# A change to a kernel

A Trainium2 kernel in Tile for eight cores. Each change is traced through the code before it is run; then its result is given, and at the end why.

## The inputs

From the reference program:

~~~python
kernel_name = 'mk_adj_preln_d2_adj_r2_c30c23'
~~~

The reference program's inputs, by name, type and shape, before any split over the cores:

~~~text
x: bfloat16 [8, 1024, 128]
adj: bfloat16 [1024, 1024]
L0_gnn_W: bfloat16 [128, 128]
L0_gnn_b_lin: bfloat16 [128]
L0_gnn_b: bfloat16 [128]
L1_gnn_Wc: bfloat16 [128, 128]
L1_gnn_bc: bfloat16 [128]
L1_gnn_g1: bfloat16 [128]
L1_gnn_be1: bfloat16 [128]
L1_gnn_Wq: bfloat16 [128, 128]
L1_gnn_Wk: bfloat16 [128, 128]
L1_gnn_Wv: bfloat16 [128, 128]
L1_gnn_Wo: bfloat16 [128, 128]
L1_gnn_bo: bfloat16 [128]
L1_gnn_g2: bfloat16 [128]
L1_gnn_be2: bfloat16 [128]
L1_gnn_W1: bfloat16 [128, 256]
L1_gnn_b1: bfloat16 [256]
L1_gnn_W2: bfloat16 [256, 128]
L1_gnn_b2: bfloat16 [128]
L1_gnn_g3: bfloat16 [128]
L1_gnn_be3: bfloat16 [128]
~~~

## The kernel

This version passes the check below. Parts that the changes do not touch are left out, as marked.

~~~python
from concourse import bass, mybir
from concourse.masks import make_identity
from concourse.libnrt import ArmIdentity
from concourse.replica_groups import get_dma_mask_from_physical
BF = mybir.dt.bfloat16
F32 = mybir.dt.float32
I32 = mybir.dt.int32
AF = mybir.ActivationFunctionType
ALU = mybir.AluOpType
P = 128
NT = 8
N = 1024
D = 128
H = 4
EPS = 1e-5
L0_SHIFT = 50.0
CHEB_STEPS = 4
RHO = 0.6
WARM = 11
LAG = 6
REP = 32
POOL_MASKS = (16, 18, 20, 23, 25, 27)
CHUNKS = ((0, 4), (4, 2), (6, 2))
def input_shard_spec():
    return {"x": (("core_a", "core_b", "hbm"), None, None)}
def kernel(tc, ins, outs):
    nc = tc.nc
    out = outs[0]
    with (
        tc.tile_pool(name="const", bufs=1) as cp,
        tc.tile_pool(name="work", bufs=2) as wp,
        tc.tile_pool(name="prob", bufs=8) as pp,
        tc.tile_pool(name="small", bufs=4) as sp,
        tc.tile_pool(name="psS", bufs=2, space=bass.MemoryType.PSUM) as psS,
        tc.tile_pool(name="psB", bufs=3, space=bass.MemoryType.PSUM) as psB,
        tc.tile_pool(name="psE", bufs=1, space=bass.MemoryType.PSUM) as psE,
    ):
        def S_ps(dt=F32):
            return psS.tile([P, 1024], dt, name="ps_s", tag="s")
        def S_1(shape, dt=F32):
            return S_ps(dt)[:, 0 : shape[1]]
        def B_ps(shape=(P, 512), dt=F32):
            return psB.tile(list(shape), dt, name="ps_b", tag="b")
        def E_ps(shape=(P, 512), dt=F32):
            return psE.tile(list(shape), dt, name="ps_e", tag="e")
        def const(name, shape, dt=BF):
            return cp.tile(list(shape), dt, name=name)
        x_sb = const("x_sb", [P, NT, D])
        for c, (t0, nb) in enumerate(CHUNKS):
            eng = nc.scalar if c == 0 else nc.sync
            eng.dma_start(out=x_sb[:, t0 : t0 + nb], in_=ins["x"][0, t0 * P : (t0 + nb) * P].rearrange("(p t) d -> p t d", t=nb))
        nc.scalar.preload_act_table_set("natural_log_exp_and_others")
        ident = const("ident", [P, P])
        make_identity(nc, ident[:])
        ones = const("ones", [P, P])
        nc.vector.memset(ones[:], 1.0)
        wide = const("wide", [P, 512])
        nc.vector.memset(wide[:], 0.0)
        ps = E_ps()
        for _ in range(WARM):
            nc.tensor.matmul(ps[:], lhsT=ones[:], rhs=wide[:], start=True, stop=True)
        def keep_warm(ps, n):
            for _ in range(n):
                nc.tensor.matmul(ps[:, 0:512], lhsT=ones[:], rhs=wide[:], start=True, stop=True)
        W0 = const("W0", [P, D])
        nc.sync.dma_start(out=W0[:], in_=ins["L0_gnn_W"][:, :])
        def col(name, key):
            n = ins[key].shape[0] // P
            raw = const(name + "_raw", [P, n])
            nc.sync.dma_start(out=raw[:], in_=ins[key][:].rearrange("(t p) -> p t", p=P))
            t = const(name, [P, n], F32)
            nc.gpsimd.tensor_copy(out=t[:], in_=raw[:])
            return t
        def row(name, key):
            t = const(name, [P, D])
            nc.sync.dma_start(out=t[:], in_=ins[key][:].partition_broadcast(P))
            return t
        A = const("A", [P, NT, N])
# ... lines 79 to 84 left out
        wts = {}
# ... lines 86 to 89 left out
        g1c = col("g1c", "L1_gnn_g1")
        be1c = col("be1c", "L1_gnn_be1")
        bo_c = col("bo_c", "L1_gnn_bo")
        g2c = col("g2c", "L1_gnn_g2")
        be2c = col("be2c", "L1_gnn_be2")
        W1 = const("W1", [P, 256])
        nc.sync.dma_start(out=W1[:], in_=ins["L1_gnn_W1"][:, :])
        W2 = const("W2", [P, 2, D])
        nc.sync.dma_start(out=W2[:], in_=ins["L1_gnn_W2"][:, :].rearrange("(t p) d -> p t d", p=P))
        b1c = col("b1c", "L1_gnn_b1")
        b2c = col("b2c", "L1_gnn_b2")
        g3_r = row("g3_r", "L1_gnn_g3")
        be3_r = row("be3_r", "L1_gnn_be3")
        onesf = const("onesf", [P, P], F32)
# ... lines 104 to 110 left out
        def rsqrt_newton(r, var, nt, between=()):
            def t(name, dt=F32):
                return sp.tile([P, nt], dt, name=name, tag=f"{name}{nt}")
# ... lines 114 to 130 left out
        def ln(dst, src, nt, rstd="act", sides=None):
            st = sp.tile([P, nt, 6], F32, name="st", tag=f"st{nt}")
            mv = sp.tile([P, nt, 2], F32, name="mv", tag=f"mv{nt}")
            for t in range(nt):
                nc.vector.bn_stats(out=st[:, t], in_=src(t))
            for t in range(nt):
                nc.vector.bn_aggr(out=mv[:, t], in_=st[:, t])
            r = sp.tile([P, nt], F32, name="r", tag=f"r{nt}")
            if rstd == "act":
                lv = sp.tile([P, nt], F32, name="lv", tag=f"lv{nt}")
                nc.scalar.activation(out=lv[:], in_=mv[:, :, 1], func=AF.Ln, bias=eps_t[:])
                nc.scalar.activation(out=r[:], in_=lv[:], func=AF.Exp, scale=-0.5)
            elif rstd == "newton":
                rsqrt_newton(r, mv[:, :, 1], nt)
            else:
                ve = sp.tile([P, nt], F32, name="ve", tag=f"ve{nt}")
                nc.vector.tensor_scalar(out=ve[:], in0=mv[:, :, 1], scalar1=EPS, scalar2=None, op0=ALU.add)
                nc.gpsimd.tensor_tensor(out=r[:], in0=ve[:], in1=mhalf[:, 0:nt], op=ALU.pow)
            sides = sides or (nc.vector,) * nt
            if nc.scalar in sides:
                nmr = sp.tile([P, nt], F32, name="nmr", tag=f"nmr{nt}")
                nc.vector.scalar_tensor_tensor(out=nmr[:], in0=mv[:, :, 0], scalar=-1.0, in1=r[:], op0=ALU.mult, op1=ALU.mult)
            for t in range(nt):
                if sides[t] is nc.scalar:
                    nc.scalar.activation(out=dst(t), in_=src(t), func=AF.Identity, scale=r[:, t : t + 1], bias=nmr[:, t : t + 1])
                else:
                    sides[t].tensor_scalar(out=dst(t), in0=src(t), scalar1=mv[:, t, 0:1], scalar2=r[:, t : t + 1],
                                           op0=ALU.subtract, op1=ALU.mult)
        def transposes(src, nt):
            ps = S_ps(BF)
            for t in range(nt):
                nc.tensor.transpose(ps[:, t * P : (t + 1) * P], src(t), ident[:])
            return ps[:, 0 : nt * P]
        def relu_to_cols(dst, ps, t0, nb, eng):
            o = dst[:, t0 * P : (t0 + nb) * P].rearrange("d (p t) -> d t p", t=nb)
            i = ps.rearrange("d (t p) -> d t p", t=nb)
            if eng is nc.scalar:
                nc.scalar.activation(out=o, in_=i, func=AF.Relu)
            else:
                nc.vector.tensor_scalar(out=o, in0=i, scalar1=0.0, scalar2=None, op0=ALU.max)
        sched = tc.manual_schedule(engines={mybir.EngineType.PE})
        sched.__enter__()
        xz = const("xz", [P, NT, D])
        xrT = const("xrT", [P, N])
        hT = [const(f"hT{k}", [P, 512]) for k in range(2)]
        V0 = const("V0", [P, NT, 129])
        nc.gpsimd.memset(V0[:, :, 128:129], 1.0)
        AT = const("AT", [P, NT, N])
        S = const("S", [P, NT, N])
        e = const("e", [P, NT])
        E = const("E", [P, NT, P])
        En = const("En", [P, NT, P])
        cs = const("cs", [P, 2], F32)
        mu4 = const("four_mu", [P, 1], F32)
        xb = const("xb", [P, NT, D], F32)
        y = const("y", [P, NT, D], F32)
        def transpose_A(t):
            ps = B_ps((P, N), BF)
            for j in range(NT):
                nc.tensor.transpose(ps[:, j * P : (j + 1) * P], A[:, t, j * P : (j + 1) * P], ident[:])
            src = ps[:].rearrange("p (j i) -> p j i", j=NT)
            dst = AT[:, :, t * P : (t + 1) * P]
            if t in (1, 4):
                nc.scalar.activation(out=dst, in_=src, func=AF.Copy)
            else:
                nc.vector.tensor_copy(out=dst, in_=src)
        def column_sums(t):
            for j in range(NT):
                nc.tensor.matmul(dps[:, 1, j], lhsT=A[:, t, j * P : (j + 1) * P], rhs=ones[:, 0:REP],
                                 start=(t == 0 and j == 0), stop=(t == NT - 1), skip_group_check=True)
        def row_sums(t):
            for j in range(NT):
                nc.tensor.matmul(dps[:, 0, t], lhsT=AT[:, j, t * P : (t + 1) * P], rhs=ones[:, 0:REP],
                                 start=False, stop=(j == NT - 1), skip_group_check=True)
        pes = []
        def l0_scores(m):
            ps = S_ps()
            for hf in range(2):
                nc.tensor.matmul(ps[:, hf * 512 : hf * 512 + 512], lhsT=hT[m // 4][:, (m % 4) * P : (m % 4 + 1) * P],
                                 rhs=hT[hf][:], start=True, stop=True)
            pe = pp.tile([P, N], BF, name="pe", tag="pe")
            nc.scalar.activation(out=pe[:], in_=ps[:], func=AF.Exp, bias=sh_t[:])
            pes.append(pe)
        def colsum(V, w):
            ps = B_ps((P, w))
            for t in range(NT):
                nc.tensor.matmul(ps[:], lhsT=ones[:], rhs=V(t), start=(t == 0), stop=(t == NT - 1))
            return ps
        for t0 in (0, 4):
            ln(lambda t: xz[:, t0 + t], lambda t: x_sb[:, t0 + t], 4,
               sides=(nc.vector, nc.vector, nc.gpsimd, nc.scalar) if t0 == 0 else (nc.vector, nc.gpsimd, nc.vector, nc.scalar))
        dps = E_ps((P, 2, NT, REP))
        def take_A(t):
            transpose_A(t)
            column_sums(t)
        take_A(0)
        take_A(1)
        for k, (t0, nb) in enumerate(CHUNKS):
# ... lines 229 to 232 left out
        ps = S_ps()
        for hf in range(2):
# ... lines 235 to 244 left out
        for hf in range(2):
# ... lines 246 to 257 left out
        ps = colsum(lambda t: V0[:, t], 129)
# ... lines 259 to 262 left out
        def matvec(v, M):
            ps = E_ps((P, NT, REP))
            for j in range(NT):
                for i in range(NT):
                    nc.tensor.matmul(ps[:, i], lhsT=M[:, j, i * P : (i + 1) * P], rhs=v[:, j : j + 1].broadcast_to([P, REP]),
                                     start=(j == 0 and i == 0), stop=(j == NT - 1), skip_group_check=True)
                if j == 3:
                    yield
            return ps[:, :, 0]
        def eig():
            with tc.high_priority():
                dsb = sp.tile([P, 2, NT], F32, name="dsb", tag="dsb")
                nc.vector.tensor_copy(out=dsb[:], in_=dps[:, :, :, 0])
                ub = sp.tile([P, NT], BF, name="ub", tag="ub")
                nc.vector.tensor_tensor(out=ub[:], in0=dsb[:, 0], in1=dsb[:, 1], op=ALU.add)
                nc.vector.tensor_scalar(out=e[:], in0=dsb[:, 0], scalar1=0.0, scalar2=None, op0=ALU.is_equal)
            yield
            with tc.high_priority():
                tot = E_ps((P, NT))
                nc.tensor.matmul(tot[:], lhsT=ones[:], rhs=ub[:], start=True, stop=True)
                tr = sp.tile([P, 1], F32, name="tr", tag="tr")
                nc.vector.tensor_reduce(out=tr[:], in_=tot[:], axis=mybir.AxisListType.X, op=ALU.add)
                nc.vector.tensor_scalar(out=tr[:], in0=tr[:], scalar1=RHO / N, scalar2=1e-6, op0=ALU.mult, op1=ALU.max)
                nc.vector.reciprocal(out=cs[:, 0:1], in_=tr[:])
                nc.vector.tensor_scalar(out=cs[:, 1:2], in0=cs[:, 0:1], scalar1=2.0, scalar2=None, op0=ALU.mult)
                v_prev = ones[:, 0:NT]
                v_cur = sp.tile([P, NT], BF, name="vk", tag="vk")
                nc.vector.tensor_scalar(out=v_cur[:], in0=ub[:], scalar1=cs[:, 0:1], scalar2=None, op0=ALU.mult)
            yield
            for k in range(CHEB_STEPS):
                with tc.high_priority():
                    u = yield from matvec(v_cur, S)
                    if k < CHEB_STEPS - 1:
                        v_new = sp.tile([P, NT], BF, name="vk", tag="vk")
                        nc.vector.scalar_tensor_tensor(out=v_new[:], in0=u, scalar=cs[:, 1:2], in1=v_prev, op0=ALU.mult, op1=ALU.subtract)
                        v_prev, v_cur = v_cur[:], v_new
                yield
            with tc.high_priority():
                pr = sp.tile([P, 3, NT], F32, name="pr", tag="pr")
                us = sp.tile([P, NT], F32, name="us", tag="us")
                nc.vector.tensor_copy(out=us[:], in_=u)
                nc.vector.tensor_tensor(out=pr[:, 0], in0=v_cur[:], in1=v_cur[:], op=ALU.mult)
                nc.vector.tensor_tensor(out=pr[:, 1], in0=us[:], in1=v_cur[:], op=ALU.mult)
                nc.vector.tensor_tensor(out=pr[:, 2], in0=us[:], in1=us[:], op=ALU.mult)
                dots = E_ps((P, 3 * NT))
                nc.tensor.matmul(dots[:], lhsT=onesf[:], rhs=pr[:].rearrange("p a b -> p (a b)"), start=True, stop=True)
                dd = const("dd", [P, 3], F32)
                nc.vector.tensor_reduce(out=dd[:], in_=dots[:].rearrange("p (a b) -> p a b", a=3), axis=mybir.AxisListType.X, op=ALU.add)
                mu = const("mu", [P, 2], F32)
                nc.vector.reciprocal(out=mu[:, 0:1], in_=dd[:, 0:1])
                nc.vector.tensor_scalar(out=mu[:, 0:1], in0=mu[:, 0:1], scalar1=dd[:, 1:2], scalar2=2e-8, op0=ALU.mult, op1=ALU.add)
                nc.vector.reciprocal(out=mu[:, 1:2], in_=mu[:, 0:1])
                nc.vector.tensor_scalar(out=mu4[:], in0=mu[:, 1:2], scalar1=4.0, scalar2=None, op0=ALU.mult)
        eg = eig()
        step = lambda: next(eg, None)
        step()
        l0_scores(4)
        step()
        l0_scores(5)
        def nat(t):
            t0, nb = next((a, b) for a, b in CHUNKS if a <= t < a + b)
            return bass.ds(t0 * P + t - t0, P, step=nb)
        av = [B_ps((P, 3 * 129)) for _ in range(3)]
        def av_slice(i):
            return av[i // 3][:, (i % 3) * 129 : (i % 3) * 129 + 129]
        def l0_mask(m):
            pm = pp.tile([P, N], BF, name="pm", tag="pm", bufs=4)
            nc.vector.tensor_tensor(out=pm[:], in0=pes[m][:], in1=AT[:, m], op=ALU.mult)
            return pm
        def l0_av(m, pm):
            for i in range(NT):
                nc.tensor.matmul(av_slice(i), lhsT=pm[:, nat(i)], rhs=V0[:, m],
                                 start=(m == 0 and i % 3 == 0), stop=False, skip_group_check=True)
        def add_S(t, eng):
            eng.tensor_tensor(out=S[:, t], in0=A[:, t], in1=AT[:, t], op=ALU.add)
        add_S(6, nc.gpsimd)
        add_S(7, nc.gpsimd)
        nc.gpsimd.tensor_tensor(out=E[:], in0=ident[:].unsqueeze(1).broadcast_to([P, NT, P]),
                                in1=e[:].unsqueeze(2).broadcast_to([P, NT, P]), op=ALU.mult)
        for t0, nb in CHUNKS:
            nc.gpsimd.tensor_copy(out=En[:, t0 : t0 + nb].rearrange("q t p -> q (t p)").rearrange("q (t p) -> q t p", t=nb),
                                  in_=E[:, t0 : t0 + nb].rearrange("q t p -> q (t p)").rearrange("q (p t) -> q t p", t=nb))
        add_S(0, nc.vector)
# ... lines 346 to 354 left out
        for m in range(NT):
            l0_av(m, pms[m])
            if m + 2 < NT:
                pms.append(l0_mask(m + 2))
            if m in (3, 4):
                step()
        for i in range(NT):
            nc.tensor.matmul(av_slice(i), lhsT=En[:, i], rhs=vs0[:], start=False, stop=True, skip_group_check=True)
        step()
        rs = const("rs", [P, NT], F32)
        yz = const("yz", [P, NT, D])
        hxT = const("hxT", [P, N])
        G = const("G", [P, NT, D])
        Gb = const("Gb", [P, NT, D])
        for k in range(3):
            n = min(3, NT - 3 * k)
            nc.vector.reciprocal(out=rs[:, 3 * k : 3 * k + n],
                                 in_=av[k][:, 0 : n * 129].rearrange("p (t d) -> p t d", d=129)[:, :, 128])
        def y_ln(t0):
            for i in range(t0, t0 + 4):
                nc.vector.scalar_tensor_tensor(out=y[:, i], in0=av_slice(i)[:, 0:128], scalar=rs[:, i : i + 1], in1=xb[:, i],
                                               op0=ALU.mult, op1=ALU.add)
            ln(lambda t: yz[:, t0 + t], lambda t: y[:, t0 + t], 4, sides=(nc.scalar, nc.vector, nc.vector, nc.scalar))
        def y_cols(c):
            t0, nb = CHUNKS[c]
            if c == 0:
                ps = transposes(lambda t: yz[:, t0 + t], nb)
            else:
                ps = B_ps((P, nb * P), BF)
                for t in range(nb):
                    nc.tensor.transpose(ps[:, t * P : (t + 1) * P], yz[:, t0 + t], ident[:])
                ps = ps[:]
            relu_to_cols(hxT, ps, t0, nb, nc.scalar if c != 2 else nc.vector)
        def g_half(hf):
            h4 = slice(hf * 4, hf * 4 + 4)
            ps = S_ps()
            for t in range(4):
                nc.tensor.matmul(ps[:, t * P : (t + 1) * P], lhsT=hxT[:, (hf * 4 + t) * P : (hf * 4 + t + 1) * P], rhs=wts["Wc"][:], start=True, stop=True)
            src = ps[:, 0:512].rearrange("p (t d) -> p t d", t=4)
            if hf == 0:
                nc.scalar.activation(out=G[:, h4], in_=src, func=AF.Copy)
            else:
                nc.vector.tensor_copy(out=G[:, h4], in_=src)
            nc.gpsimd.tensor_tensor(out=Gb[:, h4], in0=G[:, h4], in1=bc_r[:].unsqueeze(1).broadcast_to([P, 4, D]), op=ALU.subtract)
        y_ln(0)
        step()
        step()
        step()
        y_ln(4)
        y_cols(0)
        step()
        g_half(0)
        warm = S_ps()
        keep_warm(warm, 4)
        y_cols(1)
        y_cols(2)
        step()
        keep_warm(warm, 2)
        g_half(1)
        keep_warm(warm, 2)
        for _ in eg:
            pass
        x1T = [const(f"x1T{k}", [P, 512]) for k in range(2)]
        x1b = [const(f"x1b{k}", [P, 512]) for k in range(2)]
        qT = [const(f"qT{k}", [P, 512]) for k in range(2)]
        kT = [const(f"kT{k}", [P, 512]) for k in range(2)]
        V = [const(f"V{k}", [P, 4, H, 33]) for k in range(2)]
        for k in range(2):
            nc.gpsimd.memset(V[k][:, :, :, 32:33], 1.0)
        vsum = const("vsum", [P, H * 33])
        vs_ps = []
        def x1_pre(hf):
            U = B_ps()
            for i in range(4):
                for t in range(NT):
                    nc.tensor.matmul(U[:, i * P : (i + 1) * P], lhsT=AT[:, t, (hf * 4 + i) * P : (hf * 4 + i + 1) * P], rhs=G[:, t],
                                     start=(t == 0), stop=(t == NT - 1))
            h = wp.tile([P, 4, D], F32, name="h", tag="h")
            nc.vector.scalar_tensor_tensor(out=h[:].rearrange("p t d -> p (t d)"), in0=U[:], scalar=mu4[:],
                                           in1=Gb[:, hf * 4 : hf * 4 + 4].rearrange("p t d -> p (t d)"), op0=ALU.mult, op1=ALU.subtract)
            z = wp.tile([P, 4, D], BF, name="z", tag="z")
            ln(lambda t: z[:, t], lambda t: h[:, t], 4, sides=(nc.vector, nc.scalar, nc.vector, nc.scalar) if hf == 0 else (nc.vector, nc.vector, nc.vector, nc.gpsimd))
            return z
        def x1_t(hf, z):
            sl = slice(hf * 512, hf * 512 + 512)
            zt = E_ps((P, 512), BF)
            for t in range(4):
                nc.tensor.transpose(zt[:, t * P : (t + 1) * P], z[:, t], ident[:])
            hr = wp.tile([P, 512], BF, name="hr", tag="hr")
            nc.scalar.activation(out=hr[:], in_=zt[:], func=AF.Relu, scale=g1c[:], bias=be1c[:])
            nc.vector.tensor_tensor(out=x1T[hf][:], in0=hr[:], in1=hxT[:, sl], op=ALU.add)
            nc.gpsimd.tensor_scalar(out=x1b[hf][:], in0=x1T[hf][:], scalar1=bo_c[:], scalar2=None, op0=ALU.add)
        def x1_qk(hf):
            ps = B_ps()
            nc.tensor.matmul(ps[:], lhsT=wts["Wk"][:], rhs=x1T[hf][:], start=True, stop=True)
            nc.scalar.activation(out=kT[hf][:], in_=ps[:], func=AF.Copy)
            ps = E_ps()
            nc.tensor.matmul(ps[:], lhsT=wts["Wq"][:], rhs=x1T[hf][:], start=True, stop=True)
            nc.vector.tensor_copy(out=qT[hf][:], in_=ps[:])
        def x1_v(hf):
            ps = B_ps()
            for t in range(4):
                nc.tensor.matmul(ps[:, t * P : (t + 1) * P], lhsT=x1T[hf][:, t * P : (t + 1) * P], rhs=wts["Wv"][:], start=True, stop=True)
            nc.vector.tensor_copy(out=V[hf][:, :, :, 0:32], in_=ps[:].rearrange("p (t h d) -> p t h d", t=4, h=H))
        scale = 1.0 / (32.0 ** 0.5)
        yb = const("yb", [P, NT, D], F32)
        every = [const(f"every{c}", [P, 8, nb * D]) for c, (_, nb) in enumerate(CHUNKS)]
        fin = [const(f"fin{c}", [P, nb * D]) for c, (_, nb) in enumerate(CHUNKS)]
        accs = {}
        groups = [(c, m0, g) for c, (t0, nb) in enumerate(CHUNKS) for m0 in range(0, NT, 4 // nb) for g in range(2)]
        def cols(tiles, t0, nb):
            return tiles[t0 // 4][:, (t0 % 4) * P : (t0 % 4 + nb) * P]
        def scores(i):
            c, m0, g = groups[i]
            t0, nb = CHUNKS[c]
            w, mg = nb * P, 4 // nb
            ps = S_ps()
            for k in range(mg):
                m = m0 + k
                for h in (2 * g, 2 * g + 1):
                    o = (h % 2) * 512 + k * w
                    nc.tensor.matmul(ps[:, o : o + w], lhsT=kT[m // 4][32 * h : 32 * h + 32, (m % 4) * P : (m % 4 + 1) * P],
                                     rhs=cols(qT, t0, nb)[32 * h : 32 * h + 32], start=True, stop=True)
            pe = pp.tile([P, 1024], BF, name="pe", tag="pe")
            nc.scalar.activation(out=pe[:], in_=ps[:], func=AF.Exp, scale=scale)
            pm = pp.tile([P, 2, mg, w], BF, name="pm1", tag="pm1", bufs=9)
            eng = nc.gpsimd if i in POOL_MASKS else nc.vector
            with tc.high_priority():
                eng.tensor_tensor(out=pm[:], in0=pe[:].rearrange("p (h k n) -> p h k n", h=2, k=mg),
                                  in1=AT[:, m0 : m0 + mg, t0 * P : t0 * P + w].unsqueeze(1).broadcast_to([P, 2, mg, w]), op=ALU.mult)
            return pm
        def weigh(i, pm):
            c, m0, g = groups[i]
            t0, nb = CHUNKS[c]
            mg = 4 // nb
            if m0 == 0 and g == 0:
                accs[c] = [B_ps((P, 2, H, 33)) for _ in range(nb // 2)]
            acc = accs[c]
            for k in range(mg):
                for h in (2 * g, 2 * g + 1):
                    for b in range(nb):
                        nc.tensor.matmul(acc[b // 2][:, b % 2, h], lhsT=pm[:, h % 2, k, b * P : (b + 1) * P], rhs=V[(m0 + k) // 4][:, (m0 + k) % 4, h],
                                         start=(m0 + k + g + h == 0 and b % 2 == 0), stop=False, skip_group_check=True)
            if m0 + mg == NT and g == 1:
# ... lines 499 to 503 left out
        def ffn_in(c):
# ... lines 505 to 507 left out
            on = wp.tile([P, nb, H, 32], BF, name="on", tag=f"on{nb}")
            for k, a in enumerate(acc):
                rec = sp.tile([P, 2, H], F32, name="rec", tag="rec")
# ... lines 511 to 518 left out
            onT = wp.tile([P, w], BF, name="onT", tag=f"onT{nb}")
# ... lines 520 to 526 left out
                nc.tensor.matmul(ps[:, t * P : (t + 1) * P], lhsT=onT[:, t * P : (t + 1) * P], rhs=wts["Wo"][:], start=False, stop=True,
                                 skip_group_check=True)
            z = wp.tile([P, nb, D], BF, name="z2", tag=f"z2{nb}")
            if c < 1:
                ln(lambda t: z[:, t], lambda t: ps[:, t * P : (t + 1) * P], nb)
            else:
                st = sp.tile([P, nb, 6], F32, name="st", tag=f"st{nb}")
                mv = sp.tile([P, nb, 2], F32, name="mv", tag=f"mv{nb}")
# ... lines 535 to 538 left out
                ve = sp.tile([P, nb], F32, name="ve", tag=f"ve{nb}")
                nc.vector.tensor_scalar(out=ve[:], in0=mv[:, :, 1], scalar1=EPS, scalar2=None, op0=ALU.add)
                r = sp.tile([P, nb], F32, name="r", tag=f"r{nb}")
# ... lines 542 to 555 left out
        st3, r3, nm3, z3s = {}, {}, {}, {}
        def up_mm(c):
            w = CHUNKS[c][1] * P
            up[c] = ps = S_ps() if c == 0 else B_ps()
            for j in range(2):
                nc.tensor.matmul(ps[:, j * w : j * w + w], lhsT=W1[:, j * P : (j + 1) * P], rhs=x2T[c][:], start=True, stop=True)
        def gelu(c):
            w = CHUNKS[c][1] * P
            for j in range(2):
                nc.scalar.activation(out=gls[c][:, j], in_=up[c][:, j * w : j * w + w], func=AF.Gelu, bias=b1c[:, j : j + 1])
        def down_pre(c, alloc):
            nb = CHUNKS[c][1]
            down[c] = ps = alloc((P, nb * P))
            for t in range(nb):
                nc.tensor.matmul(ps[:, t * P : (t + 1) * P], lhsT=x2b[c][:, bass.ds(t, P, step=nb)], rhs=ident[:], start=(t == 0), stop=False,
                                 skip_group_check=True)
        def down_mm(c):
            nb = CHUNKS[c][1]
            for j in range(2):
                for t in range(nb):
                    nc.tensor.matmul(down[c][:, t * P : (t + 1) * P], lhsT=gls[c][:, j, bass.ds(t, P, step=nb)], rhs=W2[:, j],
                                     start=False, stop=(j == 1), skip_group_check=True)
        def ln3_stats(c):
            nb = CHUNKS[c][1]
            st = sp.tile([P, nb, 6], F32, name="st", tag=f"st{nb}")
            mv = sp.tile([P, nb, 2], F32, name="mv", tag=f"mv3{c}", bufs=1)
            for t in range(nb):
                nc.vector.bn_stats(out=st[:, t], in_=down[c][:, t * P : (t + 1) * P])
            for t in range(nb):
                nc.vector.bn_aggr(out=mv[:, t], in_=st[:, t])
            st3[c] = mv
        def ln3_rstd(c, between=()):
            nb = CHUNKS[c][1]
            r3[c] = r = sp.tile([P, nb], F32, name="r", tag=f"r3{c}", bufs=1)
            if c == 2:
                rsqrt_newton(r, st3[c][:, :, 1], nb, between)
            else:
                ve = sp.tile([P, nb], F32, name="ve", tag=f"ve{nb}")
                nc.vector.tensor_scalar(out=ve[:], in0=st3[c][:, :, 1], scalar1=EPS, scalar2=None, op0=ALU.add)
                nc.gpsimd.tensor_tensor(out=r[:], in0=ve[:], in1=mhalf[:, 0:nb], op=ALU.pow)
        def ln3_shift(c):
            nb = CHUNKS[c][1]
            nm3[c] = sp.tile([P, nb], F32, name="nmr", tag=f"nmr3{c}", bufs=1)
            nc.vector.scalar_tensor_tensor(out=nm3[c][:], in0=st3[c][:, :, 0], scalar=-1.0, in1=r3[c][:], op0=ALU.mult, op1=ALU.mult)
        def ln3_apply(c):
            nb = CHUNKS[c][1]
            z3s[c] = z3 = wp.tile([P, nb, D], BF, name="z3", tag=f"z3{c}", bufs=1)
            for t in range(nb):
                src = down[c][:, t * P : (t + 1) * P]
                if c != 1:
                    nc.vector.tensor_scalar(out=z3[:, t], in0=src, scalar1=st3[c][:, t, 0:1], scalar2=r3[c][:, t : t + 1],
                                            op0=ALU.subtract, op1=ALU.mult)
                else:
                    nc.scalar.activation(out=z3[:, t], in_=src, func=AF.Identity, scale=r3[c][:, t : t + 1], bias=nm3[c][:, t : t + 1])
        zgs = {}
        def scale_out(c):
            t0, nb = CHUNKS[c]
            zgs[c] = zg = wp.tile([P, nb, D], BF, name="zg", tag=f"zg{c}", bufs=1)
            nc.vector.tensor_tensor(out=zg[:], in0=z3s[c][:], in1=g3_r[:].unsqueeze(1).broadcast_to([P, nb, D]), op=ALU.mult)
        def add_residual(c):
            t0, nb = CHUNKS[c]
            nc.vector.tensor_tensor(out=fin[c][:].rearrange("p (t d) -> p t d", t=nb), in0=zgs[c][:], in1=yb[:, t0 : t0 + nb], op=ALU.add)
        z0 = x1_pre(0)
        z1 = x1_pre(1)
        x1_t(0, z0)
        x1_qk(0)
        pms = {}
        queue = []
        def advance():
            for item in list(queue):
                item[1] -= 1
                if item[1] <= 0:
                    item[1] = next(item[0], None)
                    if item[1] is None:
                        queue.remove(item)
        nc.gpsimd.tensor_tensor(out=yb[:], in0=y[:], in1=be3_r[:].unsqueeze(1).broadcast_to([P, NT, D]), op=ALU.add)
        n = len(groups)
        for i in range(n + LAG):
            if i == n:
                sched.__exit__(None, None, None)
                sched = tc.manual_schedule(engines={mybir.EngineType.PE, mybir.EngineType.Activation, mybir.EngineType.DVE, mybir.EngineType.Pool})
                sched.__enter__()
            if i < n:
                if i == 2:
                    x1_t(1, z1)
                    x1_v(0)
                if i == 5:
                    x1_qk(1)
                if i == 6:
                    x1_v(1)
                if i == 8:
                    ps = E_ps((P, H * 33))
                    for t in range(NT):
                        nc.tensor.matmul(ps[:], lhsT=ones[:], rhs=V[t // 4][:, t % 4].rearrange("p h d -> p (h d)"), start=(t == 0), stop=(t == NT - 1))
                    nc.vector.tensor_copy(out=vsum[:], in_=ps[:])
                pms[i] = scores(i)
            if i >= LAG:
                k = i - LAG
                weigh(k, pms.pop(k))
                c, m0, g = groups[k]
# ... lines 656 to 662 left out
        last = ffn_in(2)
        next(tail1)
        next(last)
        next(tail1)
        for _ in tail0:
            pass
        up_mm(0)
        gelu(0)
        next(last)
        next(tail1)
        next(last)
        down_pre(0, S_1)
        next(tail1)
        next(last)
        down_mm(0)
        for _ in tail1:
            pass
        for _ in last:
# ... lines 681 to 723 left out
~~~

## The check

Each version is built for the chip and then run in the instruction-level simulator with its race detector on. The run must end, and the outputs must be finite and agree with the reference within bounds. A version can fail by a data race, a semaphore race, a deadlock, NaN or inf, wrong values, a read of memory that it has not written, or a refusal by the build. The simulator fills memory that was never written with NaN and refuses most reads of bytes that still belong to an earlier tile. Tile gives a tile its slot at its first write; tiles of one tag take their slots in the order in which the code first writes them, while other ready work may be reordered; a deadlock over slots is found when the kernel is built.

## Change 1, to the kernel above

~~~diff
--- before.py
+++ after.py
@@ -19,6 +19,10 @@
 WARM = 11
 LAG = 6
 REP = 32
+SUM_LO, SUM_HI = 1e-30, 1e30
+EIG_TOL = 2e-4
+NORM2_MAX = 424.0
+SAFE_STEPS = 2048
 POOL_MASKS = (16, 18, 20, 23, 25, 27)
 CHUNKS = ((0, 4), (4, 2), (6, 2))
 def input_shard_spec():
@@ -182,6 +186,13 @@
         En = const("En", [P, NT, P])
         cs = const("cs", [P, 2], F32)
         mu4 = const("four_mu", [P, 1], F32)
+        dd = const("dd", [P, 3], F32)
+        mu = const("mu", [P, 2], F32)
+        bad = const("bad", [P, 1], I32)
+        blk = const("blk", [P, H])
+        nc.gpsimd.memset(blk[:], 0.0)
+        for h in range(H):
+            nc.gpsimd.memset(blk[32 * h : 32 * h + 32, h : h + 1], 1.0)
         xb = const("xb", [P, NT, D], F32)
         y = const("y", [P, NT, D], F32)
         def transpose_A(t):
@@ -306,9 +317,7 @@
                 nc.vector.tensor_tensor(out=pr[:, 2], in0=us[:], in1=us[:], op=ALU.mult)
                 dots = E_ps((P, 3 * NT))
                 nc.tensor.matmul(dots[:], lhsT=onesf[:], rhs=pr[:].rearrange("p a b -> p (a b)"), start=True, stop=True)
-                dd = const("dd", [P, 3], F32)
                 nc.vector.tensor_reduce(out=dd[:], in_=dots[:].rearrange("p (a b) -> p a b", a=3), axis=mybir.AxisListType.X, op=ALU.add)
-                mu = const("mu", [P, 2], F32)
                 nc.vector.reciprocal(out=mu[:, 0:1], in_=dd[:, 0:1])
                 nc.vector.tensor_scalar(out=mu[:, 0:1], in0=mu[:, 0:1], scalar1=dd[:, 1:2], scalar2=2e-8, op0=ALU.mult, op1=ALU.add)
                 nc.vector.reciprocal(out=mu[:, 1:2], in_=mu[:, 0:1])
@@ -362,6 +371,7 @@
             nc.tensor.matmul(av_slice(i), lhsT=En[:, i], rhs=vs0[:], start=False, stop=True, skip_group_check=True)
         step()
         rs = const("rs", [P, NT], F32)
+        okay = const("okay", [P, 2 * NT + 2 + 2 * NT * H])
         yz = const("yz", [P, NT, D])
         hxT = const("hxT", [P, N])
         G = const("G", [P, NT, D])
@@ -396,6 +406,33 @@
             else:
                 nc.vector.tensor_copy(out=G[:, h4], in_=src)
             nc.gpsimd.tensor_tensor(out=Gb[:, h4], in0=G[:, h4], in1=bc_r[:].unsqueeze(1).broadcast_to([P, 4, D]), op=ALU.subtract)
+        def check(dst, src, limit, op):
+            nc.gpsimd.tensor_scalar(out=dst, in0=src, scalar1=limit, scalar2=None, op0=op)
+        def check_l0():
+            check(okay[:, 0:NT], rs[:], SUM_LO, ALU.is_ge)
+            check(okay[:, NT : 2 * NT], rs[:], SUM_HI, ALU.is_le)
+            uv = sp.tile([P, 2], F32, name="uv", tag="uv")
+            nc.gpsimd.tensor_tensor(out=uv[:, 0:1], in0=dd[:, 2:3], in1=dd[:, 0:1], op=ALU.mult)
+            nc.gpsimd.tensor_tensor(out=uv[:, 1:2], in0=dd[:, 1:2], in1=dd[:, 1:2], op=ALU.mult)
+            nc.gpsimd.tensor_scalar(out=uv[:, 1:2], in0=uv[:, 1:2], scalar1=1.0 + EIG_TOL, scalar2=None, op0=ALU.mult)
+            nc.gpsimd.tensor_tensor(out=uv[:, 0:1], in0=uv[:, 1:2], in1=uv[:, 0:1], op=ALU.subtract)
+            check(okay[:, 2 * NT : 2 * NT + 1], uv[:, 0:1], 0.0, ALU.is_ge)
+            check(okay[:, 2 * NT + 1 : 2 * NT + 2], mu[:, 0:1], 0.0, ALU.is_ge)
+        def norms():
+            ps = E_ps((P, 2, NT, H))
+            for a in range(2):
+                for t in range(NT):
+                    nc.tensor.matmul(ps[:, a, t], lhsT=sqs[a][t // 4][:, (t % 4) * P : (t % 4 + 1) * P], rhs=blk[:],
+                                     start=(a == 0 and t == 0), stop=True, skip_group_check=True)
+            nc.vector.tensor_scalar(out=okay[:, 2 * NT + 2 :], in0=ps[:].rearrange("p a t h -> p (a t h)"), scalar1=NORM2_MAX, scalar2=None,
+                                    op0=ALU.is_le)
+            okm = sp.tile([P, 1], BF, name="okm", tag="okm")
+            nc.vector.tensor_reduce(out=okm[:], in_=okay[:], axis=mybir.AxisListType.X, op=ALU.min)
+            return okm
+        def unsafe(okm):
+            ps = E_ps((P, 1))
+            nc.tensor.matmul(ps[:], lhsT=ones[:], rhs=okm[:], start=True, stop=True)
+            nc.vector.tensor_scalar(out=bad[:], in0=ps[:], scalar1=P - 0.5, scalar2=None, op0=ALU.is_lt)
         y_ln(0)
         step()
         step()
@@ -422,7 +459,11 @@
         for k in range(2):
             nc.gpsimd.memset(V[k][:, :, :, 32:33], 1.0)
         vsum = const("vsum", [P, H * 33])
-        vs_ps = []
+        sqs = [[const(f"sq{a}{k}", [P, 512]) for k in range(2)] for a in range(2)]
+        def squares():
+            for a, src in enumerate((qT, kT)):
+                for k in range(2):
+                    nc.gpsimd.tensor_tensor(out=sqs[a][k][:], in0=src[k][:], in1=src[k][:], op=ALU.mult)
         def x1_pre(hf):
             U = B_ps()
             for i in range(4):
@@ -457,7 +498,9 @@
                 nc.tensor.matmul(ps[:, t * P : (t + 1) * P], lhsT=x1T[hf][:, t * P : (t + 1) * P], rhs=wts["Wv"][:], start=True, stop=True)
             nc.vector.tensor_copy(out=V[hf][:, :, :, 0:32], in_=ps[:].rearrange("p (t h d) -> p t h d", t=4, h=H))
         scale = 1.0 / (32.0 ** 0.5)
-        yb = const("yb", [P, NT, D], F32)
+        yb = const("yb", [P, 2, NT, D], F32)
+        nc.gpsimd.memset(yb[:, 1], 0.0)
+        zg = [const(f"zg{c}", [P, 2, nb, D]) for c, (_, nb) in enumerate(CHUNKS)]
         every = [const(f"every{c}", [P, 8, nb * D]) for c, (_, nb) in enumerate(CHUNKS)]
         fin = [const(f"fin{c}", [P, nb * D]) for c, (_, nb) in enumerate(CHUNKS)]
         accs = {}
@@ -607,14 +650,13 @@
                                             op0=ALU.subtract, op1=ALU.mult)
                 else:
                     nc.scalar.activation(out=z3[:, t], in_=src, func=AF.Identity, scale=r3[c][:, t : t + 1], bias=nm3[c][:, t : t + 1])
-        zgs = {}
         def scale_out(c):
             t0, nb = CHUNKS[c]
-            zgs[c] = zg = wp.tile([P, nb, D], BF, name="zg", tag=f"zg{c}", bufs=1)
-            nc.vector.tensor_tensor(out=zg[:], in0=z3s[c][:], in1=g3_r[:].unsqueeze(1).broadcast_to([P, nb, D]), op=ALU.mult)
+            nc.vector.tensor_tensor(out=zg[c][:, 0], in0=z3s[c][:], in1=g3_r[:].unsqueeze(1).broadcast_to([P, nb, D]), op=ALU.mult)
         def add_residual(c):
             t0, nb = CHUNKS[c]
-            nc.vector.tensor_tensor(out=fin[c][:].rearrange("p (t d) -> p t d", t=nb), in0=zgs[c][:], in1=yb[:, t0 : t0 + nb], op=ALU.add)
+            nc.vector.tensor_tensor(out=fin[c][:].rearrange("p (t d) -> p t d", t=nb), in0=zg[c][:, bass.ds(is_bad, 1)].squeeze(1),
+                                    in1=yb[:, bass.ds(is_bad, 1), t0 : t0 + nb].squeeze(1), op=ALU.add)
         z0 = x1_pre(0)
         z1 = x1_pre(1)
         x1_t(0, z0)
@@ -628,11 +670,159 @@
                     item[1] = next(item[0], None)
                     if item[1] is None:
                         queue.remove(item)
-        nc.gpsimd.tensor_tensor(out=yb[:], in0=y[:], in1=be3_r[:].unsqueeze(1).broadcast_to([P, NT, D]), op=ALU.add)
+        nc.gpsimd.tensor_tensor(out=yb[:, 0], in0=y[:], in1=be3_r[:].unsqueeze(1).broadcast_to([P, NT, D]), op=ALU.add)
+        def safe():
+            def scratch(a, b, dt=BF):
+                v = S[:, a:b].rearrange("p a b -> p (a b)")
+                return v.bitcast(F32) if dt is F32 else v
+            def small(name, shape, dt=F32):
+                return cp.tile(list(shape), dt, name="safe_" + name)
+            def natural(tiles, t):
+                t0, nb = next((a, b) for a, b in CHUNKS if a <= t < a + b)
+                return tiles[t0 // 4][:, bass.ds((t0 % 4) * P + t - t0, P, step=nb)]
+            def graph_rows(t):
+                t0, nb = next((a, b) for a, b in CHUNKS if a <= t < a + b)
+                g = pp.tile([P, N], BF, name="g", tag="pm1", bufs=9)
+                nc.sync.dma_start(out=g[:], in_=ins["adj"][t0 * P : (t0 + nb) * P, :].rearrange("(p t) n -> p t n", t=nb)[:, t - t0])
+                return g
+            v, w, f, c, tot = small("v", [P, NT], BF), small("w", [P, NT]), small("f", [P, 1]), small("c", [P, 1]), small("tot", [P, NT])
+            def apply_S(v):
+                ps = S_ps()[:, 0 : NT * 2].rearrange("p (t k) -> p t k", k=2)
+                for j in range(NT):
+                    for i in range(NT):
+                        nc.tensor.matmul(ps[:, i], lhsT=S[:, j, i * P : (i + 1) * P], rhs=v[:, j : j + 1].broadcast_to([P, 2]),
+                                         start=(j == 0 and i == 0), stop=(j == NT - 1), skip_group_check=True)
+                return ps[:, :, 0]
+            nc.vector.memset(v[:], 1.0)
+            nc.vector.tensor_copy(out=w[:], in_=apply_S(v))
+            ps = S_ps()[:, 0:NT]
+            nc.tensor.matmul(ps, lhsT=onesf[:], rhs=w[:], start=True, stop=True)
+            nc.vector.tensor_reduce(out=c[:], in_=ps, axis=mybir.AxisListType.X, op=ALU.add)
+            nc.vector.tensor_scalar(out=c[:], in0=c[:], scalar1=1.0 / N, scalar2=1e-6, op0=ALU.mult, op1=ALU.max)
+            with tc.For_i(0, SAFE_STEPS):
+                nc.vector.scalar_tensor_tensor(out=w[:], in0=v[:], scalar=c[:], in1=apply_S(v), op0=ALU.mult, op1=ALU.add)
+                ps = S_ps()[:, 0:NT]
+                nc.tensor.matmul(ps, lhsT=onesf[:], rhs=w[:], start=True, stop=True)
+                nc.vector.tensor_reduce(out=f[:], in_=ps, axis=mybir.AxisListType.X, op=ALU.add)
+                nc.vector.reciprocal(out=f[:], in_=f[:])
+                nc.vector.tensor_scalar(out=v[:], in0=w[:], scalar1=f[:], scalar2=float(N), op0=ALU.mult, op1=ALU.mult)
+            pr = small("pr", [P, 2, NT])
+            nc.vector.tensor_copy(out=tot[:], in_=apply_S(v))
+            nc.vector.tensor_tensor(out=pr[:, 0], in0=v[:], in1=v[:], op=ALU.mult)
+            nc.vector.tensor_tensor(out=pr[:, 1], in0=tot[:], in1=v[:], op=ALU.mult)
+            ps = S_ps()[:, 0 : 2 * NT]
+            nc.tensor.matmul(ps, lhsT=onesf[:], rhs=pr[:].rearrange("p a b -> p (a b)"), start=True, stop=True)
+            dots = small("dots", [P, 2])
+            nc.vector.tensor_reduce(out=dots[:], in_=ps.rearrange("p (a b) -> p a b", a=2), axis=mybir.AxisListType.X, op=ALU.add)
+            nc.vector.reciprocal(out=dots[:, 0:1], in_=dots[:, 0:1])
+            nc.vector.tensor_scalar(out=dots[:, 0:1], in0=dots[:, 0:1], scalar1=dots[:, 1:2], scalar2=2e-8, op0=ALU.mult, op1=ALU.add)
+            nc.vector.reciprocal(out=dots[:, 0:1], in_=dots[:, 0:1])
+            nc.vector.tensor_scalar(out=mu4[:], in0=dots[:, 0:1], scalar1=4.0, scalar2=None, op0=ALU.mult)
+            sc, tm = scratch(0, 2, F32), scratch(2, 4, F32)
+            mx, sm = small("mx", [P, 1]), small("sm", [P, 1])
+            def soft():
+                nc.vector.tensor_reduce(out=mx[:], in_=sc, axis=mybir.AxisListType.X, op=ALU.max)
+                nc.vector.tensor_scalar(out=mx[:], in0=mx[:], scalar1=-1.0, scalar2=None, op0=ALU.mult)
+                pe = pp.tile([P, N], BF, name="pe", tag="pe")
+                nc.scalar.activation(out=pe[:], in_=sc, func=AF.Exp, bias=mx[:])
+                nc.vector.tensor_reduce(out=sm[:], in_=pe[:], axis=mybir.AxisListType.X, op=ALU.add)
+                nc.vector.reciprocal(out=sm[:], in_=sm[:])
+                ps = transposes(lambda j: pe[:, j * P : (j + 1) * P], NT)
+                pt = pp.tile([P, N], BF, name="pt", tag="pm", bufs=4)
+                nc.vector.tensor_copy(out=pt[:], in_=ps)
+                return pt
+            def average(pt, V, w):
+                ps = S_ps()[:, 0:w]
+                for j in range(NT):
+                    nc.tensor.matmul(ps, lhsT=pt[:, j * P : (j + 1) * P], rhs=V(j), start=(j == 0), stop=(j == NT - 1))
+                return ps
+            for t in range(NT):
+                g = graph_rows(t)
+                ps = S_ps()
+                for hf in range(2):
+                    nc.tensor.matmul(ps[:, hf * 512 : hf * 512 + 512], lhsT=natural(hT, t), rhs=hT[hf][:], start=True, stop=True)
+                nc.vector.tensor_tensor(out=sc, in0=ps[:], in1=g[:], op=ALU.mult)
+                nc.vector.tensor_scalar(out=tm, in0=sc, scalar1=0.0, scalar2=-1e16, op0=ALU.is_equal, op1=ALU.mult)
+                nc.vector.tensor_tensor(out=sc, in0=sc, in1=tm, op=ALU.add)
+                av = average(soft(), lambda j: V0[:, j, 0:128], D)
+                nc.vector.scalar_tensor_tensor(out=y[:, t], in0=av, scalar=sm[:], in1=xb[:, t], op0=ALU.mult, op1=ALU.add)
+            def norm(dst, src):
+                ln(lambda t: dst[:, t], src, dst.shape[1], rstd="pow")
+            for c0 in (0, 4):
+                norm(yz[:, c0 : c0 + 4], lambda t: y[:, c0 + t])
+            for t0, nb in CHUNKS:
+                relu_to_cols(hxT, transposes(lambda t: yz[:, t0 + t], nb), t0, nb, nc.vector)
+            for hf in range(2):
+                g_half(hf)
+            for hf in range(2):
+                U = S_ps()
+                for i in range(4):
+                    for t in range(NT):
+                        nc.tensor.matmul(U[:, i * P : (i + 1) * P], lhsT=AT[:, t, (hf * 4 + i) * P : (hf * 4 + i + 1) * P], rhs=G[:, t],
+                                         start=(t == 0), stop=(t == NT - 1))
+                h = wp.tile([P, 4, D], F32, name="h", tag="h")
+                nc.vector.scalar_tensor_tensor(out=h[:].rearrange("p t d -> p (t d)"), in0=U[:, 0:512], scalar=mu4[:],
+                                               in1=Gb[:, hf * 4 : hf * 4 + 4].rearrange("p t d -> p (t d)"), op0=ALU.mult, op1=ALU.subtract)
+                z = wp.tile([P, 4, D], BF, name="z", tag="z")
+                norm(z, lambda t: h[:, t])
+                zt = transposes(lambda t: z[:, t], 4)
+                hr = wp.tile([P, 512], BF, name="hr", tag="hr")
+                nc.scalar.activation(out=hr[:], in_=zt, func=AF.Relu, scale=g1c[:], bias=be1c[:])
+                nc.vector.tensor_tensor(out=x1T[hf][:], in0=hr[:], in1=hxT[:, hf * 512 : hf * 512 + 512], op=ALU.add)
+                for dst, wt in ((qT, "Wq"), (kT, "Wk")):
+                    ps = S_ps()[:, 0:512]
+                    nc.tensor.matmul(ps, lhsT=wts[wt][:], rhs=x1T[hf][:], start=True, stop=True)
+                    nc.vector.tensor_copy(out=dst[hf][:], in_=ps)
+                ps = S_ps()[:, 0:512]
+                for t in range(4):
+                    nc.tensor.matmul(ps[:, t * P : (t + 1) * P], lhsT=x1T[hf][:, t * P : (t + 1) * P], rhs=wts["Wv"][:], start=True, stop=True)
+                nc.vector.tensor_copy(out=xz[:, hf * 4 : hf * 4 + 4], in_=ps.rearrange("p (t d) -> p t d", t=4))
+                nc.vector.tensor_scalar(out=x1T[hf][:], in0=x1T[hf][:], scalar1=bo_c[:], scalar2=None, op0=ALU.add)
+            on = small("on", [P, H, 32], BF)
+            onT, xT, xbT = small("onT", [P, P], BF), small("xT", [P, P], BF), small("xbT", [P, P], BF)
+            z = small("z", [P, 1, D], BF)
+            gl = small("gl", [P, 2, P], BF)
+            zf = small("zf", [P, D])
+            for t in range(NT):
+                g = graph_rows(t)
+                for h in range(H):
+                    ps = S_ps()
+                    for hf in range(2):
+                        nc.tensor.matmul(ps[:, hf * 512 : hf * 512 + 512], lhsT=natural(qT, t)[32 * h : 32 * h + 32],
+                                         rhs=kT[hf][32 * h : 32 * h + 32], start=True, stop=True)
+                    nc.vector.scalar_tensor_tensor(out=sc, in0=ps[:], scalar=scale, in1=g[:], op0=ALU.mult, op1=ALU.mult)
+                    nc.vector.tensor_scalar(out=tm, in0=g[:], scalar1=1e9, scalar2=-1e9, op0=ALU.mult, op1=ALU.add)
+                    nc.vector.tensor_tensor(out=sc, in0=sc, in1=tm, op=ALU.add)
+                    av = average(soft(), lambda j: xz[:, j, 32 * h : 32 * h + 32], 32)
+                    nc.vector.tensor_scalar(out=on[:, h], in0=av, scalar1=sm[:], scalar2=None, op0=ALU.mult)
+                nc.vector.tensor_copy(out=onT[:], in_=transposes(lambda _: on[:].rearrange("p h d -> p (h d)"), 1))
+                ps = S_ps()[:, 0:P]
+                nc.tensor.matmul(ps, lhsT=natural(x1T, t), rhs=ident[:], start=True, stop=False)
+                nc.tensor.matmul(ps, lhsT=onT[:], rhs=wts["Wo"][:], start=False, stop=True)
+                norm(z, lambda _: ps)
+                nc.vector.tensor_scalar(out=xT[:], in0=transposes(lambda _: z[:, 0], 1), scalar1=g2c[:], scalar2=be2c[:], op0=ALU.mult, op1=ALU.add)
+                nc.vector.tensor_scalar(out=xbT[:], in0=xT[:], scalar1=b2c[:], scalar2=None, op0=ALU.add)
+                ps = S_ps()[:, 0 : 2 * P]
+                for j in range(2):
+                    nc.tensor.matmul(ps[:, j * P : (j + 1) * P], lhsT=W1[:, j * P : (j + 1) * P], rhs=xT[:], start=True, stop=True)
+                for j in range(2):
+                    nc.scalar.activation(out=gl[:, j], in_=ps[:, j * P : (j + 1) * P], func=AF.Gelu, bias=b1c[:, j : j + 1])
+                ps = S_ps()[:, 0:P]
+                nc.tensor.matmul(ps, lhsT=xbT[:], rhs=ident[:], start=True, stop=False)
+                for j in range(2):
+                    nc.tensor.matmul(ps, lhsT=gl[:, j], rhs=W2[:, j], start=False, stop=(j == 1))
+                norm(z, lambda _: ps)
+                nc.vector.tensor_tensor(out=zf[:], in0=z[:, 0], in1=g3_r[:], op=ALU.mult)
+                nc.vector.tensor_tensor(out=zf[:], in0=zf[:], in1=be3_r[:], op=ALU.add)
+                c, (t0, nb) = next((c, k) for c, k in enumerate(CHUNKS) if k[0] <= t < sum(k))
+                nc.vector.tensor_tensor(out=zg[c][:, 1, t - t0], in0=zf[:], in1=y[:, t], op=ALU.add)
         n = len(groups)
         for i in range(n + LAG):
             if i == n:
                 sched.__exit__(None, None, None)
+                is_bad = nc.values_load(bad[0:1, 0:1], min_val=0, max_val=1)
+                with tc.If(is_bad > 0, preferred_fallthrough_block=False):
+                    safe()
                 sched = tc.manual_schedule(engines={mybir.EngineType.PE, mybir.EngineType.Activation, mybir.EngineType.DVE, mybir.EngineType.Pool})
                 sched.__enter__()
             if i < n:
@@ -643,6 +833,13 @@
                     x1_qk(1)
                 if i == 6:
                     x1_v(1)
+                if i == 7:
+                    check_l0()
+                    squares()
+                if i == 14:
+                    okm = norms()
+                if i == 17:
+                    unsafe(okm)
                 if i == 8:
                     ps = E_ps((P, H * 33))
                     for t in range(NT):
~~~

### Trace

1. Hunks in order.
 - Constants: SUM_LO, SUM_HI, EIG_TOL, NORM2_MAX, SAFE_STEPS.
 - `dd` and `mu` hoisted out of `eig`. New `bad` [P,1] I32 and `blk` [P,4] BF with memsets on Pool.
 - `okay` [P, 82] BF. Helpers `check`, `check_l0`, `norms`, `unsafe`; the last two use tag "e" (one PSUM buffer).
 - `vs_ps` removed. `sqs`: four [P,512] BF tiles, and `squares`.
 - `yb` gains a leading dimension of 2, with half 1 cleared. `zg[c]` becomes a constant [P,2,nb,D]; `zgs` goes.
 - `scale_out` writes half 0; `add_residual` reads half `is_bad` of both.
 - `safe()`: a slow path using tags "s", "pe", "pm", "pm1", "h", "z", "hr" and S as scratch.
 - `i == n`: `values_load`, `tc.If`, `safe()`. Calls at i = 7, 14 and 17.

2. Trip counts. CHUNKS (0,4) gives 8 x 2 = 16 groups, and the two others give 4 x 2 = 8 each, so n = 32. With LAG 6 the loop runs i = 0..37. The calls at 7, 14 and 17 all lie under `if i < n`, and `is_bad` is made at i = 32.

3. Who writes `dd` and `mu` before `check_l0`? The last section of `eig` writes dd by `tensor_reduce` and mu by `reciprocal`. `for _ in eg: pass` exhausts the generator before `x1_pre(0)`, so the writes precede i = 7 in the code. The names are closures over the outer tiles. dd holds v.v, u.v and u.u at columns 0, 1 and 2, so the test is (u.v)^2 * 1.0002 - (u.u)(v.v) >= 0, as intended.

4. Is every column of `okay` written? Columns 0:8 and 8:16 come from rs, 16 from uv, 17 from mu, and 18:82 from `norms` (2*8*4 = 64). The total is 82, equal to 2*8+2+64. The reduce to `okm` reads only written bytes. rs is [P,8], written by three reciprocals of 3, 3 and 2 columns.

5. `blk`: the whole tile is cleared, then four memsets cover partitions 0:32, 32:64, 64:96, 96:128 at column h. These are Pool instructions on overlapping bytes; each core rewrites its own 16 partitions, and Tile tracks the write-after-write as well.

6. `squares` at i = 7 reads qT and kT halves 0 and 1. `x1_qk(0)` ran before the loop and `x1_qk(1)` at i = 5, so all four are written. Operands are SBUF and Pool touches no PSUM in any new line of `check_l0` or `squares`.

7. `norms` accumulation flags: 16 matmuls into one bank, disjoint columns of 4, with start only at a = 0, t = 0. The Trainium skill's PSUM page says the first_mm matmul clears the bits of the whole bank on the quadrants written, and later matmuls without it overwrite where the bit is clear. M is 128, so all four quadrants are cleared. Each output is written once, so no partial sum is lost.

8. Tag "e" with one buffer: could PE order jam? At i = 8 vsum takes it and the DVE copy releases it. At 14 norms takes it, and the DVE `is_le` releases it. At 17 `unsafe` takes it after okm, whose inputs come from Pool work issued at 7. `dots`, `zt` and the Wq product precede. Nothing at PE position 17 feeds back into okm, so there is no cycle. The PE order is program order, and x1 stages 2 and 5 are already before it.

9. `okm` is a BF output of `tensor_reduce`. Does the builder refuse low-precision accumulation? The op is min of values 0 and 1, which is selection, not accumulation; every other reduce here writes F32. Nothing printed shows a refusal for min. This stays a residual risk. The values are exact in bf16, and the ones-matmul gives 128 against 127.5.

10. `bad` is int32 from a 0/1 compare on DVE, reading PSUM. `values_load(bad[0:1,0:1])` follows in code at i = 32, so a tracked read follows the write. min 0 and max 1 match the dimension of 2.

11. Normal path, is_bad = 0: `zg[c][:,0]` is written by `scale_out`, `yb[:,0]` by Pool before the loop. zg half 1 is unwritten but unread. A dependency taken over both halves only adds order. Dynamic operands for DVE are plain offsets along the free dimension; the shape after squeeze(1) is [P,nb,D], matching fin.

12. Does the If starve a tag? At i = 32, weigh has covered groups 0..25, so masks 26..31 still hold six of nine "pm1" slots. `graph_rows` needs slots for 16 tiles in turn. Question: must the fourth wait for mask 26, consumed in the code only after the block? Slots come from a free pool, and each g is last read inside `safe`, but that does not show that the block can start while masks 26..31 hold six slots. "pe" tiles were all read before i = 32. Tag "s": the safe path holds one tile at a time through evacuation; `up_mm(0)` and `down_pre(0, S_1)` come later. What ffn_in(0) holds is left out.

13. Does `safe` corrupt the accumulations in flight? `accs` sit in tag "b" banks; `safe` allocates only "s" banks. It never writes V, fin or x1b. It overwrites y, x1T, mu4, hxT, S and xz, but only on the taken path, whose output is zg half 1 with `yb[:,1]` equal to zero.

14. Operand legality inside `safe`, built even when not run: `sc` is S rows 0:2, 2*1024 bf16 = 4096 bytes = 1024 F32; `tm` rows 2:4. DVE lines take at most one PSUM tensor: `in0=ps[:], in1=g[:]`, and `in1=apply_S(v)`. `ln` with "pow" sends only SBUF to Pool, since `sides` is nc.vector. K = 32 matmuls use equal start partitions 32h for both operands, and each ps is closed by a DVE read before the slot is reused. The two halves of one h stay in one row tile. `bn_stats` reads [P,128].

15. Names in `safe`: `c` is first a tile, then rebound in the last statement of each final-loop trip, after the For_i that uses it. `h` is a tile in the hf loop and an index later. Lambdas are called at once, so late binding does no harm. `onT` columns: `transposes(...,1)` gives [P,128], equal to onT.

16. Would drawn inputs take the slow path? q and k are bounded at squared norm 424 per head; rs limits span 1e±30 with a shift of 50, where e^50 is 5e21. The eigen test allows a squared sine of 2e-4, wide against bf16 error. If taken, steps 13 to 15 find no wrong formula, though 2048 simulated trips would be long.

17. Space: yb adds 4 KiB, sqs 4 KiB, zg about 2 KiB, and `safe` a few KiB; scratch reuses S. Growth is small beside the 208 KiB usable. Lines 681-723 are left out, so a remaining use of `zgs` cannot be excluded.

18. Weighing: no printed line leads to a failure. The riskiest new access is the DVE read `zg[c][:, bass.ds(is_bad, 1)]`, closed by `scale_out` writing half 0 with bad equal to 0. The residual risks are builder checks on the bf16 min reduce and the conditional block. The forecast is that the version passes.

Verdict before the run: it passes the check (chance of passing: 69 in 100).

### Result

The version deadlocked.

~~~text
concourse.bass_interp.DeadlockException: Deadlock detected!
Tile V0_1074 (needed by I-1076, InstMemset from kernel.py::460) is waiting for a slot of tag 'V0' (without tag= or offset=, a tile's tag is its name) of pool 'const' (bufs=1); all of that tag's slots are held by V0_222.
If the tiles on a line above must be live at the same time, raise bufs= for their tag or give some of them another tag.
Core 0, ins I-1307, InstMatmult from kernel.py::539 deadlocked waiting for instruction I-1076, InstMemset from kernel.py::460 to complete in instruction I-1307
Core 0, ins I-1307, InstMatmult from kernel.py::539 deadlocked waiting for instruction I-1257, InstTensorCopy from kernel.py::499 to complete in instruction I-1307
Core 0, ins I-1308, InstMatmult from kernel.py::539 deadlocked waiting for instruction I-1076, InstMemset from kernel.py::460 to complete in instruction I-1308
Core 0, ins I-1308, InstMatmult from kernel.py::539 deadlocked waiting for instruction I-1257, InstTensorCopy from kernel.py::499 to complete in instruction I-1308
Core 0, ins I-1308, InstMatmult from kernel.py::539 deadlocked waiting for instruction I-1307, InstMatmult from kernel.py::539 to start in instruction I-1308
Core 0, ins I-1309, InstMatmult from kernel.py::539 deadlocked waiting for instruction I-1307, InstMatmult from kernel.py::539 to start in instruction I-1309
Core 0, ins I-1310, InstMatmult from kernel.py::539 deadlocked waiting for instruction I-1076, InstMemse
~~~

## Trying a fix

The message says that V0_1074, first written by the memset at line 460, waits for the one slot of tag 'V0' in pool 'const', held by V0_222. Without `tag=` or `offset=`, a tile's tag is its name. `V0 = const("V0", [P, NT, 129])` makes V0_222; `V = [const(f"V{k}", ...)]` gives its first half the same name. Before the change the last use of the layer-0 tile was in the layer-0 code, so the slot came free. Now `average(soft(), lambda j: V0[:, j, 0:128], D)` in `safe()` reads it at i = 32, while `weigh(0)` at i = 6, the matmuls of line 539, needs the new tile's memset and the copy of line 499. Both tiles must live together. A repair must supply separate slots; a distinct name for the layer-1 pair does so without doubling every constant. No other printed constant name repeats. The message is cut inside the line for I-1310.

~~~diff
--- before.py
+++ after.py
@@ -456,5 +456,5 @@
         qT = [const(f"qT{k}", [P, 512]) for k in range(2)]
         kT = [const(f"kT{k}", [P, 512]) for k in range(2)]
-        V = [const(f"V{k}", [P, 4, H, 33]) for k in range(2)]
+        V = [const(f"Vh{k}", [P, 4, H, 33]) for k in range(2)]
         for k in range(2):
             nc.gpsimd.memset(V[k][:, :, :, 32:33], 1.0)
~~~

Tags `Vh0` and `Vh1` have slots of their own, so the memset of line 460 no longer waits for a read inside `safe()`. The old shared slot held 2064 bytes per partition; the new `Vh0` tile adds 1056 bytes before padding, which should fit. The remaining risk is a second fault hidden by the first: slots of tag "s" or "pm1" around the conditional block, the bf16 min reduce, or the dynamic reads of `zg` and `yb`. None shows in the printed lines. Chance of passing: 80 in 100.

The patched version passed the check.

The run confirms that the tag clash was the only fault this check reports; the patched version was not run on a chip. The rename cures the fault and keeps the whole change, for 1056 more bytes per partition before padding. Renaming the layer-0 constant instead would serve as well. The pass does not show whether the arm with `safe()` was executed, so that arm's values are not proven.

## Why change 1 failed

A tile is released only after all its accessors. The read in `safe` cannot move ahead of `weigh(0)`: the `If` needs `bad`, which comes from the PE matmul of `unsafe` at i = 17, and in the loop PE is under `manual_schedule`, which keeps that matmul behind `weigh(0)` at i = 6. Before the change the names clashed too. The last printed reader of the older tile was then `l0_av`, whose work does not depend on the newer tile, so the slot came free for the memset.

On a chip. The build stops while the instructions are being ordered, so no program exists and nothing reaches a chip.

The trace in hindsight. No step visited the names passed to `const`. Step 12 asked "Does the If starve a tag?" but counted only the rotating tags "pm1", "pe" and "s". Step 13 said `safe` "never writes V" and listed only writes; its read of `V0`, which lengthens that tile's life, was not followed. Step 15 checked Python names inside `safe`, not tile names. Step 18 is therefore false where it says that no printed line leads to a failure. Expanding the formatted names, and then comparing the place of each new read with the first write of the later tile, would have shown the cycle before the run.

Step 5 is also false where it says each core "rewrites its own 16 partitions". Pool cores are counted from the operand's start partition, so for h >= 1 different cores write those partitions than in the full clear. The tracked write-after-write is what orders them.

Two smaller slips changed nothing. Step 8 says that the inputs of `okm` come from Pool work issued at 7, but 64 of the 82 columns of `okay` come from the DVE compare in `norms` at 14. Step 15 says that `c` is rebound in the last statement of each final-loop trip, but it is the last but one, and the closing `tensor_tensor` uses the new `c`.

To carry over. When a change adds a late read of an old constant in a `bufs=1` pool, expand every formatted tile name and look for a later tile with the same name, whose first write must then wait for that read.
